# A change to a kernel

A Trainium2 kernel in raw Bass. Each change is traced through the code before it is run; then its result is given, and at the end why.

## The kernel

This version passes the check below. Parts that the changes do not touch are left out, as marked.

~~~python
from contextlib import ExitStack
import numpy as np
import concourse.bass as bass
from concourse import mybir
F32 = mybir.dt.float32
BF16 = mybir.dt.bfloat16
I32 = mybir.dt.int32
U32 = mybir.dt.uint32
ALU = mybir.AluOpType
ACT = mybir.ActivationFunctionType
AX = mybir.AxisListType
P = 128
EPS = 1e-5
MASKED = -1e30
ROUND = 1.5 * 2.0 ** 23
def decoder_layer(nc, x, ids, ctx_t, qkv_t, wo, gamma_beta, gate_t, w13_t, w2_lo_t, w2_hi_t, out):
    T, D = x.shape
    KD = D // P
    NT = T // P
    B = ids.shape[0]
    TB = NT // B
    S = T // B
    E2 = ctx_t.shape[2]
    VOCAB = 12500
    PER_EXPERT = VOCAB // E2
    E3 = gate_t.shape[2]
    TOPK = 2
    F3 = w13_t.shape[3] // 2
    F3R = F3 - P
    HALVES = 2
    BH = B // HALVES
    NT2H = T // P // HALVES + E2 - 1
    NT2 = HALVES * NT2H
    NT3 = TOPK * T // P + E3 - 1
    LOOP = 8
    FIRST = 6
    assert KD == 2 and TB == 2 and D == 256 and P < F3 <= 2 * P
    with ExitStack() as stack:
        def sb(name, shape, dt=F32):
            return stack.enter_context(nc.sbuf_tensor(name, shape, dt))
        def sem(name):
            return stack.enter_context(nc.semaphore(name))
        h2_dram = [nc.dram_tensor(f"h2_rows{h}", [T // HALVES, D], F32).ap() for h in range(HALVES)]
        y2_dram = nc.dram_tensor("y2_rows", [T + NT2 * P, D], F32).ap()
        h3_dram = nc.dram_tensor("h3_rows", [T, D], F32).ap()
        y3_dram = nc.dram_tensor("y3_rows", [TOPK * T + NT3 * P, D], F32).ap()
        bank = [stack.enter_context(nc.psum_tensor(f"bank{i}", [P, 512], F32)) for i in range(8)]
# ... lines 48 to 70 left out
        xh_sb = sb("xh_sb", [P, NT, D])
        x1_sb = sb("x1_sb", [P, NT, D])
        h2_sb = xn_sb
        x2_sb = x_sb
        h3_sb = h1_sb
        y2_sb = xh_sb
        y3_sb = sb("y3_sb", [P, TOPK, NT, D])
        out_sb = x1_sb
        NORMS = 4
        stats = sb("stats", [P, NORMS, NT, 6])
        meanvar = sb("meanvar", [P, NORMS, NT, 2])
        vareps = sb("vareps", [P, NORMS, NT])
        rstd = sb("rstd", [P, NORMS, NT])
        shift = sb("shift", [P, B])
        xnT_sb = sb("xnT_sb", [P, 2, KD, S])
        pT_sb = sb("pT_sb", [P, 2, KD, S])
# ... lines 87 to 92 left out
        class Routing:
            def __init__(self, tag, E, C, tiles):
# ... lines 95 to 125 left out
                self.s_table = sem(f"{tag}_s_table")
                self.s_ready = sem(f"{tag}_s_ready")
        R2 = Routing("r2", HALVES * E2, NT, NT2)
        half_first = sb("half_first", [P, NT])
        half_offset = sb("half_offset", [P, HALVES * E2])
        half_counted = sb("half_counted", [P, NT2])
        half_last = sb("half_last", [P, NT2])
        ntile_offset = sb("ntile_offset", [P, HALVES * E2])
        R3 = Routing("r3", E3, TOPK * NT, NT3)
        R2.psum, R2.psum_table = bank[7], bank[7][:, 64:64 + 3 * NT2]
        R2.rows, R3.rows = T // HALVES, T
        R3.psum, R3.psum_table = bank[4], bank[5][:, 0:3 * NT3]
# ... lines 138 to 170 left out
        s_var = [sem(f"s_var{n}") for n in range(NORMS)]
        s_rstd = [sem(f"s_rstd{n}") for n in range(NORMS)]
        s_norm = [sem(f"s_norm{n}") for n in range(NORMS)]
        s_xh = sem("s_xh")
        s_xnT = sem("s_xnT")
# ... lines 176 to 188 left out
        s_h2_out = [sem(f"s_h2_out{b}") for b in range(B)]
        s_y2_in = [sem(f"s_y2_in{b}") for b in range(B)]
        s_x2 = sem("s_x2")
        s_shift = sem("s_shift")
        s_norm3_act = sem("s_norm3_act")
        s_h3_out = sem("s_h3_out")
# ... lines 195 to 207 left out
        class ExpertBlock:
            def __init__(self, tag, routing, first_w, first_n, width, second_w, src, dst):
# ... lines 210 to 217 left out
                self.s_prod = sem(f"{tag}_prod")
                self.s_prodT = sem(f"{tag}_prodT")
                self.s_prodT_sb = sem(f"{tag}_prodT_sb")
                self.s_rest_sb = sem(f"{tag}_rest_sb")
                self.s_second = sem(f"{tag}_second")
                self.s_y = sem(f"{tag}_y")
                self.s_done = [sem(f"{tag}_done{m}") for m in range(4)]
            def scattered(self, eng, tiles):
                for m in range(4):
                    eng.wait_ge(self.s_done[m], 16 * len(range(m, tiles, 4)))
        X2 = ExpertBlock("x2", R2, ctx_sb, D, D, [ctx_sb[:, k] for k in range(KD)], h2_dram, y2_dram)
        X3 = ExpertBlock("x3", R3, w13_sb, 2 * F3, F3, [w2a_sb, w2b_sb], [h3_dram], y3_dram)
        def pipeline(eng, tiles, step, turn=lambda: None):
            def at(i):
                step(i, i % 4, i // 4, i)
            turns = (tiles - 1 - FIRST) // LOOP
            if turns < 2:
                turns = 0
            for i in range(FIRST):
                at(i)
            if turns:
                with eng.Fori(0, turns) as n:
                    turn()
                    for u in range(FIRST, FIRST + LOOP):
                        step(n * LOOP + u, u % 4, n * (LOOP // 4) + u // 4, None)
            turn()
            for i in range(FIRST + LOOP * turns, tiles + 2):
                at(i)
        block = stack.enter_context(nc.Block())
        @block.sync
        def _(sp):
            rows = x.rearrange("(c p) d -> p c d", p=P)
            for b in range(B):
                sp.dma_start(x_sb[:, b * TB:(b + 1) * TB, :], rows[:, b * TB:(b + 1) * TB, :]).then_inc(s_x[b], 16)
            sp.dma_start(ctx_sb[:, :, :, :], ctx_t).then_inc(s_ctx, 16)
            sp.dma_start(gate_sb[:, :, :], gate_t).then_inc(s_gate, 16)
            sp.dma_start(w13_sb[:, :, :, :], w13_t).then_inc(s_w13, 16)
            sp.dma_start(w2a_sb[:, :, :], w2_lo_t).then_inc(s_w2a, 16)
            sp.dma_start(w2b_sb[:, :, :], w2_hi_t).then_inc(s_w2b, 16)
            h3_rows = h3_dram.rearrange("(c p) d -> p c d", p=P)
            for b in range(B):
                sp.wait_ge(s_norm[2], TB * (b + 1))
                h2_rows = h2_dram[b // BH].rearrange("(c p) d -> p c d", p=P)
                sp.dma_start(h2_rows[:, b % BH * TB:(b % BH + 1) * TB, :], h2_sb[:, b * TB:(b + 1) * TB, :]).then_inc(s_h2_out[b], 16)
            y2_rows = y2_dram[0:T, :].rearrange("(c p) d -> p c d", p=P)
            for b in range(B):
                if b % BH == 0:
                    X2.scattered(sp, NT2H * (b // BH + 1))
                sp.dma_start(y2_sb[:, b * TB:(b + 1) * TB, :], y2_rows[:, b * TB:(b + 1) * TB, :]).then_inc(s_y2_in[b], 16)
            for b in range(B):
                sp.wait_ge(s_norm[3], b + 1)
                sp.wait_ge(s_norm3_act, b + 1)
                sp.dma_start(h3_rows[:, b * TB:(b + 1) * TB, :], h3_sb[:, b * TB:(b + 1) * TB, :]).then_inc(s_h3_out, 16)
            X3.scattered(sp, NT3)
            y3_rows = y3_dram[0:TOPK * T, :].rearrange("(k c p) d -> p k c d", k=TOPK, p=P)
# ... lines 273 to 281 left out
        def _(pool):
            pool.memset(ident[:, :], 0.0).then_inc(s_fill, 1)
            pool.memset(pow_half[:, :], -0.5).then_inc(s_fill, 1)
            pool.wait_ge(s_fill, 1)
            pool.affine_select(out=ident[:, :], in_=ident[:, :], compare_op=ALU.not_equal, fill=1.0, base=0,
                               pattern=[[-1, P]], channel_multiplier=1).then_inc(s_ident, 1)
            pool.memset(causal_bf[:, :], 0.0).then_inc(s_fill, 1)
            pool.memset(before_bf[:, :], 1.0).then_inc(s_fill, 1)
            pool.memset(ones_bf[:, :], 1.0).then_inc(s_fill, 1)
            pool.wait_ge(s_ident, 1)
            pool.tensor_copy(ident_bf[:, :], ident[:, :]).then_inc(s_const, 1)
            pool.wait_ge(s_fill, 5)
            pool.affine_select(out=causal_bf[:, :], in_=causal_bf[:, :], compare_op=ALU.is_ge, fill=MASKED, base=S - P,
                               pattern=[[-1, S]], channel_multiplier=1).then_inc(s_const, 1)
            pool.affine_select(out=before_bf[:, :], in_=before_bf[:, :], compare_op=ALU.is_gt, fill=0.0, base=0,
                               pattern=[[1, P]], channel_multiplier=-1).then_inc(s_const, 1)
            pool.iota(iota_slot[:, :], pattern=[[1, P]], base=0, channel_multiplier=0,
                      allow_small_or_imprecise_dtypes=True).then_inc(s_const, 1)
            pool.iota(iota_part[:, :], pattern=[[0, 1]], base=0, channel_multiplier=1,
                      allow_small_or_imprecise_dtypes=True).then_inc(s_const, 1)
            pool.iota(iota_col[:, :], pattern=[[1, TOPK * NT]], base=0, channel_multiplier=0,
                      allow_small_or_imprecise_dtypes=True).then_inc(s_const, 1)
            pool.iota(iota_bf[:, :], pattern=[[1, P]], base=0, channel_multiplier=0,
                      allow_small_or_imprecise_dtypes=True).then_inc(s_const, 1)
            for R in (R2, R3):
                pool.iota(R.spare[:, :], pattern=[[P, R.tiles]], base=R.C * P, channel_multiplier=1,
                          allow_small_or_imprecise_dtypes=True).then_inc(s_const, 1)
            def inverse_root(n, b):
                pool.wait_ge(s_var[n], b + 1)
                pool.tensor_tensor(rstd[:, n, b * TB:(b + 1) * TB], vareps[:, n, b * TB:(b + 1) * TB], pow_half[:, :],
                                   ALU.pow).then_inc(s_rstd[n], 1)
            def residual(b):
                pool.wait_ge(s_norm[0], TB * (b + 1))
                pool.tensor_tensor(xh_sb[:, b * TB:(b + 1) * TB, :], x_sb[:, b * TB:(b + 1) * TB, :],
                                   h1_sb[:, b * TB:(b + 1) * TB, :], ALU.add).then_inc(s_xh, 1)
            def half_ready(j):
                if j % NT2H == 0:
                    for b in range(BH):
                        pool.wait_ge(s_h2_out[j // NT2H * BH + b], 16)
            def route_by_slot(blk, start, ready=None):
                def gather(j):
                    if ready is not None:
                        ready(j)
                    if j >= 4:
                        pool.wait_ge(blk.s_rowsT, j - 3)
                    pool.indirect_dma_start(
                        out=rows_in[:, j % 4, :], out_offset=None, in_=blk.src[j * len(blk.src) // blk.tiles],
                        in_offset=bass.IndirectOffsetOnAxis(ap=blk.routing.src[:, j:j + 1].bitcast(U32), axis=0),
                    ).then_inc(blk.s_in[j % 4], 16)
                def scatter(j):
                    pool.wait_ge(blk.s_y, j + 1)
                    pool.indirect_dma_start(
                        out=blk.dst, in_=rows_out[:, j % 4, :], in_offset=None,
                        out_offset=bass.IndirectOffsetOnAxis(ap=blk.routing.dest[:, j:j + 1].bitcast(U32), axis=0),
                    ).then_inc(blk.s_done[j % 4], 16)
                if start:
                    for j in range(4):
                        gather(j)
                    return
                LAG = 3
                for j in range(blk.tiles + LAG):
                    if j + 4 < blk.tiles:
                        gather(j + 4)
                    if j >= LAG:
                        scatter(j - LAG)
            inverse_root(0, 0)
            inverse_root(0, 1)
            inverse_root(1, 0)
            inverse_root(0, 2)
            inverse_root(1, 1)
            residual(0)
            inverse_root(1, 2)
            residual(1)
            residual(2)
            for b in range(B):
                if b + 3 < B:
                    inverse_root(0, b + 3)
                if b == B - 1:
                    pool.wait_ge(R2.s_ready, 1)
                    route_by_slot(X2, True, half_ready)
                inverse_root(2, b)
                if b + 3 < B:
                    inverse_root(1, b + 3)
                    residual(b + 3)
            route_by_slot(X2, False, half_ready)
            for b in range(B):
                inverse_root(3, b)
            pool.wait_ge(s_h3_out, 16 * B)
            pool.wait_ge(R3.s_ready, 1)
            route_by_slot(X3, True)
            route_by_slot(X3, False)
        @block.vector
        def _(dve):
            for R in (R2, R3):
                dve.memset(R.carry[:, :], 1.0).then_inc(R.s_init, 1)
                dve.memset(R.goes_on[:, :, :], 1.0).then_inc(R.s_init, 1)
            dve.memset(half_first[:, :], 0.0).then_inc(R2.s_init, 1)
            dve.memset(half_offset[:, :], 0.0).then_inc(R2.s_init, 1)
            dve.memset(half_counted[:, :], 0.0).then_inc(R2.s_init, 1)
            dve.memset(half_last[:, :], float(E2 - 1)).then_inc(R2.s_init, 1)
            for R in (R2, R3):
                dve.wait_ge(R.s_init, 2)
                dve.memset(R.goes_on[:, :, 0:1], 0.0).then_inc(R.s_init, 1)
            dve.wait_ge(R2.s_init, 6)
            dve.memset(R2.carry[:, E2:E2 + 1], 0.0).then_inc(R2.s_init, 1)
            dve.memset(half_first[:, NT // 2:NT], float(E2)).then_inc(R2.s_init, 1)
            dve.memset(half_offset[:, E2:E2 + 1], float(NT2H)).then_inc(R2.s_init, 1)
            dve.memset(half_counted[:, NT2H:NT2], float(E2)).then_inc(R2.s_init, 1)
            dve.memset(half_last[:, NT2H:NT2], float(2 * E2 - 1)).then_inc(R2.s_init, 1)
            def moments(n, src, b):
                ts = range(b * TB, (b + 1) * TB)
                for t in ts:
                    dve.bn_stats(stats[:, n, t, :], src[:, t, :]).then_inc(s_stat[n], 1)
                for t in ts:
                    dve.wait_ge(s_stat[n], t + 1)
                    dve.bn_aggr(meanvar[:, n, t, :], stats[:, n, t, :]).then_inc(s_mv[n], 1)
                dve.wait_ge(s_mv[n], TB * (b + 1))
                dve.tensor_scalar(vareps[:, n, b * TB:(b + 1) * TB], meanvar[:, n, b * TB:(b + 1) * TB, 1], EPS, None,
                                  ALU.add).then_inc(s_var[n], 1)
            def normalise(n, dst, src, b):
                dve.wait_ge(s_rstd[n], b + 1)
                for t in range(b * TB, (b + 1) * TB):
                    dve.tensor_scalar(dst[:, t, :], src[:, t, :], meanvar[:, n, t, 0:1], rstd[:, n, t:t + 1],
                                      ALU.subtract, ALU.mult).then_inc(s_norm[n], 1)
            def norm_a(b):
                dve.wait_ge(s_x[b], 16)
                moments(0, x_sb, b)
            def norm_b(b):
                normalise(0, h1_sb, x_sb, b)
                dve.wait_ge(s_norm[0], TB * (b + 1))
                moments(1, h1_sb, b)
            def norm_c(b):
                normalise(1, xn_sb, h1_sb, b)
            def row_max(b):
                for i in range(TB):
                    t = b * TB + i
                    dve.wait_ge(s_score, t + 1)
                    dve.tensor_reduce(negmax[:, t:t + 1], bank[3 + i][:, 0:(i + 1) * P], AX.X, ALU.max,
                                      negate=True).then_inc(s_max, 1)
            def prob_transposed(b):
                dve.wait_ge(s_probT, b + 1)
                if b >= 2:
                    dve.wait_ge(s_attn, b - 1)
                dve.tensor_copy(probT_sb[:, b % 2, :, :], bank[5][:, 0:3 * P]).then_inc(s_probT_sb, 1)
                dve.wait_ge(s_exp, TB * (b + 1))
                dve.reciprocal(rowinv[:, b * TB:(b + 1) * TB], rowsum[:, b * TB:(b + 1) * TB]).then_inc(s_inv, 1)
            def attention_out(b):
                dve.wait_ge(s_attn, b + 1)
                dve.wait_ge(s_inv, b + 1)
                dve.wait_ge(s_xh, b + 1)
                for i in range(TB):
                    t = b * TB + i
                    dve.scalar_tensor_tensor(out=x1_sb[:, t, :], in0=bank[6][:, i * D:(i + 1) * D],
                                             scalar=rowinv[:, t:t + 1], in1=xh_sb[:, t, :], op0=ALU.mult,
                                             op1=ALU.add).then_inc(s_x1, 1)
                dve.wait_ge(s_x1, TB * (b + 1))
                moments(2, x1_sb, b)
            def token_experts():
                dve.wait_ge(s_idsT, 1)
                dve.wait_ge(R2.s_init, 12)
                for e in range(1, E2):
                    if e > 1:
                        dve.wait_ge(R2.s_step, e - 1)
                    dve.scalar_tensor_tensor(out=R2.expert[:, :], in0=bank[7][:, 0:NT], scalar=float(e * PER_EXPERT),
                                             in1=half_first[:, :] if e == 1 else R2.expert[:, :],
                                             op0=ALU.is_ge, op1=ALU.add).then_inc(R2.s_step, 1)
                dve.wait_ge(R2.s_step, E2 - 1)
            class Steps:
                def __init__(self, R, done):
                    self.R, self.n = R, done
                def step(self, ins):
                    self.n += 1
                    ins.then_inc(self.R.s_step, 1)
                def join(self):
                    dve.wait_ge(self.R.s_step, self.n)
            def slot_onehot(R):
                E, C = R.E, R.C
                dve.tensor_tensor(R.onehot[:, :, :], iota_slot[:, 0:E].rearrange("p (e o) -> p e o", o=1).to_broadcast([P, E, C]),
                                  R.expert[:, :].rearrange("p (o c) -> p o c", o=1).to_broadcast([P, E, C]),
                                  ALU.is_equal).then_inc(R.s_onehot, 1)
            def slot_ranks(R, done):
                own = Steps(R, done)
                step, join = own.step, own.join
                E, C, NTL = R.E, R.C, R.tiles
                dve.wait_ge(R.s_counts, 1)
                in_tile = R.psum[:, 0:E * C]
                totals = R.psum[:, 256:256 + E * C]
                flat = lambda a: a[:, :, :].rearrange("p e c -> p (e c)")
                step(dve.tensor_tensor_scan(flat(R.cum), flat(R.goes_on), totals, 0.0, ALU.mult, ALU.add))
                join()
                step(dve.tensor_tensor(flat(R.rank), flat(R.cum), totals, ALU.subtract))
                step(dve.tensor_scalar(R.ntile_x[:, :], R.cum[:, :, C - 1], 1.0 / P, (P - 1) / (2.0 * P), ALU.mult, ALU.add))
                join()
                step(dve.tensor_tensor(flat(R.rank), flat(R.rank), in_tile, ALU.add))
                step(dve.tensor_scalar(R.ntile[:, :], R.ntile_x[:, :], ROUND, -ROUND, ALU.add, ALU.add))
                join()
                widths = R.ntile
                if R is R2:
                    widths = ntile_offset
                    step(dve.tensor_tensor(widths[:, :], R.ntile[:, :], half_offset[:, :], ALU.add))
                    join()
                step(dve.tensor_tensor_scan(R.end[:, :], R.carry[:, :], widths[:, :], 0.0, ALU.mult, ALU.add))
                join()
                step(dve.tensor_tensor(R.start[:, :], R.end[:, :], R.ntile[:, :], ALU.subtract))
                step(dve.tensor_tensor(R.past[:, :, :],
                                       iota_slot[:, 0:NTL].rearrange("p (j o) -> p j o", o=1).to_broadcast([P, NTL, E]),
                                       R.end[:, :].rearrange("p (o e) -> p o e", o=1).to_broadcast([P, NTL, E]), ALU.is_ge))
                join()
                step(dve.scalar_tensor_tensor(out=R.rank[:, :, :],
                                              in0=R.start[:, :].rearrange("p (e o) -> p e o", o=1).to_broadcast([P, E, C]),
                                              scalar=float(P), in1=R.rank[:, :, :], op0=ALU.mult, op1=ALU.add))
                step(dve.tensor_reduce(R.tile_f[:, :], R.past[:, :, :], AX.X, ALU.add))
                join()
                step(dve.tensor_tensor(R.rank[:, :, :], R.rank[:, :, :], R.onehot[:, :, :], ALU.mult))
                if R is R2:
                    step(dve.tensor_tensor(R.tile_f[:, :], R.tile_f[:, :], half_last[:, :], ALU.min))
                    join()
                    step(dve.tensor_tensor(R.tile_expert[:, :], R.tile_f[:, :], half_counted[:, :], ALU.subtract))
                else:
                    step(dve.tensor_scalar(R.tile_expert[:, :], R.tile_f[:, :], float(E - 1), None, ALU.min))
                    join()
                step(dve.tensor_reduce(R.slot[:, :], R.rank[:, :, :].rearrange("p e c -> p c e"), AX.X, ALU.add))
                join()
                step(dve.tensor_scalar(R.tile_x[:, :], R.slot[:, :], 1.0 / P, -(P - 1) / (2.0 * P), ALU.mult, ALU.add))
                return own.n
            def slot_rows(R, done):
                own = Steps(R, done)
                step, join = own.step, own.join
                C, NTL = R.C, R.tiles
                join()
                step(dve.tensor_scalar(R.tile_of[:, :], R.tile_x[:, :], ROUND, -ROUND, ALU.add, ALU.add))
                join()
                step(dve.tensor_tensor(R.at_tile[:, :, 2, :],
                                       iota_slot[:, 0:NTL].rearrange("p (o j) -> p o j", o=1).to_broadcast([P, C, NTL]),
                                       R.tile_of[:, :].rearrange("p (c o) -> p c o", o=1).to_broadcast([P, C, NTL]),
                                       ALU.is_equal))
                step(dve.scalar_tensor_tensor(out=R.row_of[:, :], in0=R.tile_of[:, :], scalar=float(-P), in1=R.slot[:, :],
                                              op0=ALU.mult, op1=ALU.add))
                join()
                step(dve.tensor_scalar(R.at_tile[:, :, 0, :], R.at_tile[:, :, 2, :], iota_part[:, 0:1], None, ALU.mult))
                step(dve.tensor_tensor(R.at_tile[:, :, 1, :], R.at_tile[:, :, 2, :],
                                       iota_col[:, 0:C].rearrange("p (c o) -> p c o", o=1).to_broadcast([P, C, NTL]),
                                       ALU.mult))
                for c in range(C):
                    dve.tensor_scalar(R.at_row[:, c, :], iota_bf[:, :], R.row_of[:, c:c + 1], None,
                                      ALU.is_equal).then_inc(R.s_rows, 1)
                return own.n
            def slot_tables(R, done):
                own = Steps(R, done)
                step, join = own.step, own.join
                dve.wait_ge(R.s_table, 1)
                step(dve.tensor_copy(R.table[:, :, :], R.psum_table))
                join()
                step(dve.scalar_tensor_tensor(out=R.dest_f[:, :], in0=R.table[:, 1, :], scalar=float(P),
                                              in1=R.table[:, 0, :], op0=ALU.mult, op1=ALU.add))
                step(dve.scalar_tensor_tensor(out=R.unused[:, :], in0=R.table[:, 2, :], scalar=0.0, in1=R.spare[:, :],
                                              op0=ALU.is_equal, op1=ALU.mult))
                join()
                step(dve.tensor_tensor(R.dest[:, :], R.dest_f[:, :], R.unused[:, :], ALU.add))
                join()
                dve.tensor_scalar(R.src[:, :], R.dest[:, :], R.rows - 1, None, ALU.bitwise_and).then_inc(R.s_ready, 1)
            def expert_vector(blk):
                factor0 = blk.first_n - blk.width
                def step(i, m, q, known):
                    def rows_transposed(j, mj):
                        dve.wait_ge(blk.s_rowsT, j + 1)
                        if known is None or known >= 1:
                            dve.wait_ge(blk.s_first, j - 1)
                        dve.tensor_copy(rowsT[:, mj % 2, :, :], bank[mj % 2][:, 0:D]).then_inc(blk.s_rowsT_sb, 1)
                    if known == 0:
                        dve.wait_ge(blk.s_rowsT, 1)
                        dve.tensor_copy(rowsT[:, 0, :, :], bank[0][:, 0:D]).then_inc(blk.s_rowsT_sb, 1)
                    if known is None or known + 1 < blk.tiles:
                        rows_transposed(i + 1, m + 1)
                    if blk is X3 and (known is None or 2 <= known):
                        dve.wait_ge(blk.s_prodT, i - 1)
                        if known is None or known >= 4:
                            dve.wait_ge(blk.s_second, i - 3)
                        dve.tensor_copy(prodT[0:F3R, m % 2, 1, :], bank[m % 2][0:F3R, D:D + P]).then_inc(blk.s_rest_sb, 1)
                    if known is None or known < blk.tiles:
                        dve.wait_ge(blk.s_silu, i + 1)
                        if known is None or known >= 2:
                            dve.wait_ge(blk.s_prodT, i - 1)
                        dve.tensor_tensor(prod_sb[:, m % 2, 0:blk.width], silu_sb[:, m % 2, 0:blk.width],
                                          bank[2 + m % 2][:, factor0:factor0 + blk.width], ALU.mult).then_inc(blk.s_prod, 1)
                pipeline(dve, blk.tiles, step)
            norm_a(0)
            norm_a(1)
            norm_b(0)
            dve.wait_ge(s_ids, 16)
            dve.tensor_copy(ids_f[:, :], ids_sb[:, :]).then_inc(s_idsf, 1)
            norm_a(2)
            norm_b(1)
            norm_c(0)
            token_experts()
            dve.wait_ge(s_const, 9)
            slot_onehot(R2)
            norm_b(2)
            norm_c(1)
            n = slot_ranks(R2, E2 - 1)
            for b in range(B):
                row_max(b)
                if b + 2 < B:
                    norm_c(b + 2)
                prob_transposed(b)
                if b + 3 < B:
                    norm_a(b + 3)
                if b == 0:
                    n = slot_rows(R2, n)
                attention_out(b)
                if b == 0:
                    slot_tables(R2, n)
                if b + 3 < B:
                    norm_b(b + 3)
                normalise(2, h2_sb, x1_sb, b)
            expert_vector(X2)
            def best_two(t):
                dve.wait_ge(s_logit, t + 1)
                lg = bank[2 + t % 2][:, 0:E3]
                dve.max(top_val[:, t, :], lg).then_inc(s_max8, 1)
                dve.wait_ge(s_max8, t + 1)
                dve.max_index(top_idx[:, t, :], top_val[:, t, :], lg).then_inc(s_idx8, 1)
            def second_residual(b):
                dve.wait_ge(s_y2_in[b], 16)
                dve.tensor_tensor(x2_sb[:, b * TB:(b + 1) * TB, :], x1_sb[:, b * TB:(b + 1) * TB, :],
                                  y2_sb[:, b * TB:(b + 1) * TB, :], ALU.add).then_inc(s_x2, 1)
                dve.wait_ge(s_x2, b + 1)
                moments(3, x2_sb, b)
            second_residual(0)
            for b in range(B):
                if b + 1 < B:
                    second_residual(b + 1)
                t = b * TB
                dve.wait_ge(s_rstd[3], b + 1)
                dve.scalar_tensor_tensor(out=shift[:, b:b + 1], in0=meanvar[:, 3, t + 1, 0:1], scalar=-1.0,
                                         in1=rstd[:, 3, t + 1:t + 2], op0=ALU.mult, op1=ALU.mult).then_inc(s_shift, 1)
                dve.tensor_scalar(h3_sb[:, t, :], x2_sb[:, t, :], meanvar[:, 3, t, 0:1], rstd[:, 3, t:t + 1],
                                  ALU.subtract, ALU.mult).then_inc(s_norm[3], 1)
                if b >= 1:
                    best_two(TB * b - 2)
                    best_two(TB * b - 1)
            best_two(NT - 2)
            best_two(NT - 1)
            dve.wait_ge(s_idx8, NT)
            dve.tensor_copy(R3.expert[:, :].rearrange("p (k t) -> p t k", k=TOPK), top_idx[:, :, 0:TOPK]).then_inc(R3.s_step, 1)
            dve.tensor_tensor(gap[:, :], top_val[:, :, 0], top_val[:, :, 1], ALU.subtract).then_inc(s_gap, 1)
            dve.wait_ge(R3.s_init, 3)
            dve.wait_ge(R3.s_step, 1)
            slot_onehot(R3)
            slot_tables(R3, slot_rows(R3, slot_ranks(R3, 1)))
            expert_vector(X3)
            for b in range(B):
                ts = range(b * TB, (b + 1) * TB)
                dve.wait_ge(s_y3_in[b], 16 * TOPK)
                if b == 0:
                    dve.wait_ge(s_topw, TOPK)
                for t in ts:
                    dve.scalar_tensor_tensor(out=out_sb[:, t, :], in0=y3_sb[:, 0, t, :], scalar=top_w[:, 0, t:t + 1],
                                             in1=x2_sb[:, t, :], op0=ALU.mult, op1=ALU.add).then_inc(s_mix, 1)
                for t in ts:
                    dve.wait_ge(s_mix, t + 1)
                    dve.scalar_tensor_tensor(out=out_sb[:, t, :], in0=y3_sb[:, 1, t, :], scalar=top_w[:, 1, t:t + 1],
                                             in1=out_sb[:, t, :], op0=ALU.mult, op1=ALU.add).then_inc(s_sum, 1)
        @block.scalar
        def _(act):
# ... lines 647 to 653 left out
            def xn_transposed(b):
                act.wait_ge(s_xnT, b + 1)
                if b == 0:
                    act.wait_ge(s_gb, 16)
                if b >= 2:
                    act.wait_ge(s_score, TB * (b - 1))
                for k in range(KD):
                    act.activation(xnT_sb[:, b % 2, k, :], bank[0][:, k * S:(k + 1) * S], ACT.Identity,
                                   bias=gb_sb[:, 1, k:k + 1], scale=gb_sb[:, 0, k:k + 1]).then_inc(s_xnT_sb, 1)
            def projected_keys(b):
                act.wait_ge(s_pT, b + 1)
                if b >= 2:
                    act.wait_ge(s_score, TB * (b - 1))
                act.activation(pT_sb[:, b % 2, :, :], bank[1][:, :], ACT.Copy, scale=float(D) ** -0.5).then_inc(s_pT_sb, 1)
            def projected_values(b):
                act.wait_ge(s_vv, b + 1)
                if b >= 2:
                    act.wait_ge(s_attn, b - 1)
                act.activation(vv_sb[:, b % 2, :, :], bank[2][:, :], ACT.Copy).then_inc(s_vv_sb, 1)
            def exponentials(b):
                for i in range(TB):
                    t = b * TB + i
                    act.wait_ge(s_max, t + 1)
                    if b >= 2 and i == 0:
                        act.wait_ge(s_probT, b - 1)
                    act.activation(prob_sb[:, b % 2, i, 0:(i + 1) * P], bank[3 + i][:, 0:(i + 1) * P],
                                   ACT.Exp, bias=negmax[:, t:t + 1], accum_out=rowsum[:, t:t + 1]).then_inc(s_exp, 1)
# ... lines 681 to 693 left out
            def expert_scalar(blk):
                def step(i, m, q, known):
                    if known is None or known >= 2:
                        act.wait_ge(blk.s_prodT, i - 1)
                        if known is None or known >= 4:
                            act.wait_ge(blk.s_second, i - 3)
                        n = D if blk is X2 else P
                        act.activation(prodT[:, m % 2, 0:n // P, :], bank[4 + m % 2][:, 0:n], ACT.Copy).then_inc(blk.s_prodT_sb, 1)
                    if known is None or known < blk.tiles:
                        act.wait_ge(blk.s_first, i + 1)
                        if known is None or known >= 2:
                            act.wait_ge(blk.s_prod, i - 1)
                        act.activation(silu_sb[:, m % 2, 0:blk.width], bank[2 + m % 2][:, 0:blk.width], ACT.Silu).then_inc(blk.s_silu, 1)
                    if known is None or known >= 2:
                        act.wait_ge(blk.s_second, i - 1)
                        if known is None or known >= 6:
                            act.wait_ge(blk.s_done[(m + 2) % 4], (q - (1 if m < 2 else 0)) * 16)
                        act.activation(rows_out[:, (m + 2) % 4, :], bank[6 + m % 2][:, 0:D], ACT.Copy).then_inc(blk.s_y, 1)
                pipeline(act, blk.tiles, step)
            expert_scalar(X2)
            for t in range(NT):
                if t % TB == 0:
                    b = t // TB
                    act.wait_ge(s_shift, b + 1)
                    act.activation(h3_sb[:, t + 1, :], x2_sb[:, t + 1, :], ACT.Identity, bias=shift[:, b:b + 1],
                                   scale=rstd[:, 3, t + 1:t + 2]).then_inc(s_norm3_act, 1)
                act.wait_ge(s_h3T, t + 1)
                if t >= 2:
# ... lines 722 to 728 left out
        def _(pe):
            def product(dst, lhs, rhs, signal=None):
                for k, (a, c) in enumerate(zip(lhs, rhs)):
                    ins = pe.matmul(dst, a, c, start=(k == 0), stop=(k == len(lhs) - 1))
                if signal is not None:
                    ins.then_inc(signal, 1)
            def cols(a, k):
                return a[:, k * P:(k + 1) * P]
# ... lines 737 to 740 left out
            def value_output_weights():
                pe.wait_ge(s_wv, 16)
                pe.wait_ge(s_wo, 16)
                for i in range(KD):
                    product(bank[4][:, i * D:(i + 1) * D], [cols(qkv_sb[:, 2, k, :], i) for k in range(KD)],
                            [wo_sb[:, k, :] for k in range(KD)], s_vo if i == KD - 1 else None)
            def transpose_xn(b):
                pe.wait_ge(s_norm[1], TB * (b + 1))
                if b == 0:
                    pe.wait_ge(s_ident, 1)
                else:
                    pe.wait_ge(s_xnT_sb, KD * b)
                for k in range(KD):
                    for i in range(TB):
                        ins = pe.transpose(bank[0][:, k * S + i * P:k * S + (i + 1) * P], cols(xn_sb[:, b * TB + i, :], k), ident[:, :])
                ins.then_inc(s_xnT, 1)
            def project_keys(b):
                xT = xnT_sb[:, b % 2]
                pe.wait_ge(s_xnT_sb, KD * (b + 1))
                if b == 0:
                    pe.wait_ge(s_qk_sb, 1)
                else:
                    pe.wait_ge(s_pT_sb, b)
                for j in range(KD):
                    product(bank[1][:, j * S:(j + 1) * S], [cols(qk_sb[:, k, :], j) for k in range(KD)],
                            [xT[:, k, :] for k in range(KD)], s_pT if j == KD - 1 else None)
            def project_values(b):
                xT = xnT_sb[:, b % 2]
                if b == 0:
                    pe.wait_ge(s_vo_sb, 1)
                else:
                    pe.wait_ge(s_vv_sb, b)
                for i in range(TB):
                    product(bank[2][:, i * D:(i + 1) * D], [cols(xT[:, k, :], i) for k in range(KD)],
                            [vo_sb[:, k, :] for k in range(KD)], s_vv if i == TB - 1 else None)
            def scores(b):
                xT, pT = xnT_sb[:, b % 2], pT_sb[:, b % 2]
                pe.wait_ge(s_pT_sb, b + 1)
                if b == 0:
                    pe.wait_ge(s_const, 2)
                if b >= 1:
                    pe.wait_ge(s_exp, TB * b)
                for i in range(TB):
                    n = (i + 1) * P
                    dst = bank[3 + i]
                    pe.matmul(dst[:, 0:n], ident_bf[:, :], causal_bf[:, S - n:S], start=True, stop=False)
                    for k in range(KD):
                        ins = pe.matmul(dst[:, 0:n], cols(pT[:, k, :], i), xT[:, k, 0:n], start=False,
                                        stop=(k == KD - 1))
                    ins.then_inc(s_score, 1)
            def transpose_probs(b):
                pe.wait_ge(s_exp, TB * (b + 1))
                if b >= 1:
                    pe.wait_ge(s_probT_sb, b)
                for n, (i, j) in enumerate(((0, 0), (1, 0), (1, 1))):
                    ins = pe.transpose(bank[5][:, n * P:(n + 1) * P], cols(prob_sb[:, b % 2, i, :], j), ident[:, :])
                ins.then_inc(s_probT, 1)
            def attend(b):
                pe.wait_ge(s_probT_sb, b + 1)
                pe.wait_ge(s_vv_sb, b + 1)
                if b >= 1:
                    pe.wait_ge(s_x1, TB * b)
                vv, pT = vv_sb[:, b % 2], probT_sb[:, b % 2]
                product(bank[6][:, 0:D], [pT[:, 0, :]], [vv[:, 0, :]])
                product(bank[6][:, D:2 * D], [pT[:, 1, :], pT[:, 2, :]], [vv[:, 0, :], vv[:, 1, :]], s_attn)
            def slot_counts(R):
                pe.wait_ge(R.s_onehot, 1)
                flat = R.onehot[:, :, :].rearrange("p e c -> p (e c)")
                pe.matmul(R.psum[:, 0:R.E * R.C], before_bf[:, :], flat, start=True, stop=True)
                pe.matmul(R.psum[:, 256:256 + R.E * R.C], ones_bf[:, :], flat, start=True, stop=True).then_inc(R.s_counts, 1)
            def slot_table(R):
                for c in range(R.C):
                    pe.wait_ge(R.s_rows, c + 1)
                    ins = pe.matmul(R.psum_table, R.at_row[:, c, :], R.at_tile[:, c, :, :].rearrange("p a j -> p (a j)"),
                                    start=(c == 0), stop=(c == R.C - 1))
                ins.then_inc(R.s_table, 1)
            def expert_tensor(blk):
                experts = blk.routing.tile_expert
                loaded = {}
                def load_expert(j):
                    return pe.value_load(experts[0:1, bass.ds(j, 1)], min_val=0, max_val=blk.first_w.shape[2] - 1)
                def rows_transpose(j, m, q, known):
                    pe.wait_ge(blk.s_in[m % 4], q * 16)
                    if known is None or known >= 2:
                        pe.wait_ge(blk.s_rowsT_sb, j - 1)
                    if blk is X3 and (known is None or known >= 4):
                        pe.wait_ge(blk.s_rest_sb, j - 3)
                    for k in range(KD):
                        ins = pe.transpose(bank[m % 2][:, k * P:(k + 1) * P], cols(rows_in[:, m % 4, :], k), ident[:, :])
                    ins.then_inc(blk.s_rowsT, 1)
                def step(i, m, q, known):
                    if known is None or known < blk.tiles:
                        loaded[2] = load_expert(i)
                    if 0 not in loaded and (known is None or known >= 2):
                        loaded[0] = load_expert(i - 2)
                    if known == 0:
                        rows_transpose(0, 0, 1, 0)
                    if known is None or known >= 2:
                        pe.wait_ge(blk.s_prod, i - 1)
                        if known is None or known >= 4:
                            pe.wait_ge(blk.s_prodT_sb, i - 3)
                            if blk is X3:
                                pe.wait_ge(blk.s_rest_sb, i - 3)
                        src, dst = prod_sb[:, m % 2], bank[4 + m % 2]
                        pe.transpose(dst[:, 0:P], src[:, 0:P], ident[:, :])
                        if blk is X2:
                            rest = dst[:, P:2 * P]
                        else:
                            rest = bank[m % 2][0:blk.width - P, D:D + P]
                            if known is None or known < blk.tiles:
                                pe.wait_ge(blk.s_rowsT_sb, i + 1)
                        pe.transpose(rest, src[:, P:blk.width], ident[:, :]).then_inc(blk.s_prodT, 1)
                    if known is None or known + 1 < blk.tiles:
                        rows_transpose(i + 1, (m + 1) % 4, q + (2 if m == 3 else 1), None if known is None else known + 1)
                    if known is None or known < blk.tiles:
                        e = loaded[2]
                        pe.wait_ge(blk.s_rowsT_sb, i + 1)
                        if known is None or known >= 2:
                            pe.wait_ge(blk.s_prod, i - 1)
                        product(bank[2 + m % 2][:, 0:blk.first_n], [rowsT[:, m % 2, k, :] for k in range(KD)],
                                [blk.first_w[:, k, bass.ds(e, 1), :] for k in range(KD)], blk.s_first)
                    if known is None or known >= 2:
                        e = loaded[0]
                        pe.wait_ge(blk.s_prodT_sb, i - 1)
                        if blk is X3:
                            pe.wait_ge(blk.s_rest_sb, i - 1)
                        if known is None or known >= 4:
                            pe.wait_ge(blk.s_y, i - 3)
                        rest = blk.width - P
                        product(bank[6 + m % 2][:, 0:D], [prodT[:, m % 2, 0, :], prodT[0:rest, m % 2, 1, :]],
                                [blk.second_w[0][:, bass.ds(e, 1), :], blk.second_w[1][:, bass.ds(e, 1), :]], blk.s_second)
                    fresh = {k - 1: v for k, v in loaded.items() if k > 0}
                    loaded.clear()
                    loaded.update(fresh)
                def turn():
                    loaded.clear()
                pipeline(pe, blk.tiles, step, turn)
            transpose_xn(0)
            pe.wait_ge(s_idsf, 1)
            pe.transpose(bank[7][:, 0:NT], ids_f[:, :], ident[0:NT, 0:NT]).then_inc(s_idsT, 1)
            value_output_weights()
            project_keys(0)
            transpose_xn(1)
            project_values(0)
            pe.wait_ge(s_const, 3)
            slot_counts(R2)
            scores(0)
            for b in range(B):
                if b + 1 < B:
                    project_keys(b + 1)
                transpose_probs(b)
                if b + 2 < B:
                    transpose_xn(b + 2)
                if b + 1 < B:
                    project_values(b + 1)
                attend(b)
                if b == 0:
                    slot_table(R2)
                if b + 1 < B:
                    scores(b + 1)
            pe.wait_ge(s_ctx, 16)
            pe.wait_ge(R2.s_ready, 1)
            expert_tensor(X2)
            def gate(t):
                if t == 0:
                    pe.wait_ge(s_gate, 16)
                pe.wait_ge(s_h3T_sb, t + 1)
                if t >= 2:
                    pe.wait_ge(s_idx8, t - 1)
                product(bank[2 + t % 2][:, 0:E3], [h3T_sb[:, t % 2, k, :] for k in range(KD)],
                        [gate_sb[:, k, :] for k in range(KD)], s_logit)
            for t in range(NT):
                pe.wait_ge(s_norm[3] if t % TB == 0 else s_norm3_act, t // TB + 1)
                if t >= 2:
                    pe.wait_ge(s_h3T_sb, t - 1)
                for k in range(KD):
                    ins = pe.transpose(bank[t % 2][:, k * P:(k + 1) * P], cols(h3_sb[:, t, :], k), ident[:, :])
                ins.then_inc(s_h3T, 1)
                if t >= 1:
                    gate(t - 1)
            gate(NT - 1)
            slot_counts(R3)
            slot_table(R3)
            for s in (s_w13, s_w2a, s_w2b):
                pe.wait_ge(s, 16)
            pe.wait_ge(R3.s_ready, 1)
            expert_tensor(X3)
def build(nc, args):
    decoder_layer(nc, *args)
def kernel(**inputs):
    import concourse.bacc as _bacc
    from concourse import mybir as _mybir
    from concourse.bass_utils import run_bass_kernel_spmd as _run
    a = {k: np.asarray(v) for k, v in inputs.items()}
    x = a["x"]
    T, D = x.shape[0] * x.shape[1], x.shape[2]
    KD = D // P
    ctx, qkv, wo = a["ctx_2048"], a["L0_attn_qkv"], a["L0_attn_o_proj"]
    w1, w2, w3, gate = a["L0_ffn_w1"], a["L0_ffn_w2"], a["L0_ffn_w3"], a["L0_ffn_gate_w"]
    E2, E3 = ctx.shape[0], gate.shape[0]
    laid = {
        "x": x.reshape(T, D),
# ... lines 943 to 946 left out
        "gamma_beta": np.stack([a["L0_attn_gamma"], a["L0_attn_beta"]]).reshape(2, KD, P).transpose(2, 0, 1),
        "gate_t": gate.reshape(E3, KD, P).transpose(2, 1, 0),
        "w13_t": np.concatenate([w1, w3], axis=1).reshape(E3, -1, KD, P).transpose(3, 2, 0, 1),
        "w2_lo_t": w2[:, :, 0:P].transpose(2, 0, 1),
        "w2_hi_t": w2[:, :, P:].transpose(2, 0, 1),
    }
    nc = _bacc.Bacc("TRN2", target_bir_lowering=False, num_devices=1)
    arrays, args = {}, []
    for name, v in laid.items():
        v = np.ascontiguousarray(v)
        arrays[f"in_{name}"] = v
        args.append(nc.dram_tensor(f"in_{name}", v.shape, _mybir.dt.from_np(v.dtype), kind="ExternalInput").ap())
    args.append(nc.dram_tensor("out_rows", [T, D], _mybir.dt.float32, kind="ExternalOutput").ap())
# ... lines 960 to 963 left out
~~~

## The check

Each version is built for the chip and then run in the instruction-level simulator with its race detector on. The run must end, and the outputs must be finite and agree with the reference within bounds. A version can fail by a data race, a semaphore race, a deadlock, NaN or inf, wrong values, a read of memory that it has not written, or a refusal by the build. The simulator fills memory that was never written with NaN and refuses most reads of bytes that still belong to an earlier tile.

## Change 1, to the kernel above

~~~diff
--- before.py
+++ after.py
@@ -236,7 +236,7 @@
             for i in range(FIRST):
                 at(i)
             if turns:
-                with eng.Fori(0, turns) as n:
+                with nc.Fori(0, turns, engines=(eng.engine,), hint_back_edge=True) as n:
                     turn()
                     for u in range(FIRST, FIRST + LOOP):
                         step(n * LOOP + u, u % 4, n * (LOOP // 4) + u // 4, None)
@@ -318,7 +318,7 @@
                 if j % NT2H == 0:
                     for b in range(BH):
                         pool.wait_ge(s_h2_out[j // NT2H * BH + b], 16)
-            def route_by_slot(blk, start, ready=None):
+            def route_by_slot(blk, start, ready=None, between=lambda j: None):
                 def gather(j):
                     if ready is not None:
                         ready(j)
@@ -344,6 +344,7 @@
                         gather(j + 4)
                     if j >= LAG:
                         scatter(j - LAG)
+                    between(j - LAG)
             inverse_root(0, 0)
             inverse_root(0, 1)
             inverse_root(1, 0)
@@ -354,17 +355,20 @@
             residual(1)
             residual(2)
             for b in range(B):
+                if b >= 1:
+                    inverse_root(2, b - 1)
                 if b + 3 < B:
                     inverse_root(0, b + 3)
-                if b == B - 1:
-                    pool.wait_ge(R2.s_ready, 1)
-                    route_by_slot(X2, True, half_ready)
-                inverse_root(2, b)
-                if b + 3 < B:
                     inverse_root(1, b + 3)
                     residual(b + 3)
-            route_by_slot(X2, False, half_ready)
-            for b in range(B):
+            pool.wait_ge(R2.s_ready, 1)
+            route_by_slot(X2, True, half_ready)
+            inverse_root(2, B - 1)
+            def first_half_roots(j):
+                if NT2 - 3 <= j < NT2 - 3 + BH:
+                    inverse_root(3, j - (NT2 - 3))
+            route_by_slot(X2, False, half_ready, first_half_roots)
+            for b in range(BH, B):
                 inverse_root(3, b)
             pool.wait_ge(s_h3_out, 16 * B)
             pool.wait_ge(R3.s_ready, 1)
@@ -540,7 +544,7 @@
                 step(dve.tensor_tensor(R.dest[:, :], R.dest_f[:, :], R.unused[:, :], ALU.add))
                 join()
                 dve.tensor_scalar(R.src[:, :], R.dest[:, :], R.rows - 1, None, ALU.bitwise_and).then_inc(R.s_ready, 1)
-            def expert_vector(blk):
+            def expert_vector(blk, after=lambda i: None):
                 factor0 = blk.first_n - blk.width
                 def step(i, m, q, known):
                     def rows_transposed(j, mj):
@@ -564,6 +568,7 @@
                             dve.wait_ge(blk.s_prodT, i - 1)
                         dve.tensor_tensor(prod_sb[:, m % 2, 0:blk.width], silu_sb[:, m % 2, 0:blk.width],
                                           bank[2 + m % 2][:, factor0:factor0 + blk.width], ALU.mult).then_inc(blk.s_prod, 1)
+                    after(known)
                 pipeline(dve, blk.tiles, step)
             norm_a(0)
             norm_a(1)
@@ -581,47 +586,56 @@
             n = slot_ranks(R2, E2 - 1)
             for b in range(B):
                 row_max(b)
+                if b >= 1:
+                    attention_out(b - 1)
                 if b + 2 < B:
                     norm_c(b + 2)
                 prob_transposed(b)
                 if b + 3 < B:
                     norm_a(b + 3)
-                if b == 0:
                     n = slot_rows(R2, n)
-                attention_out(b)
-                if b == 0:
+                if b >= 1:
+                    normalise(2, h2_sb, x1_sb, b - 1)
+                if b == 1:
                     slot_tables(R2, n)
                 if b + 3 < B:
                     norm_b(b + 3)
-                normalise(2, h2_sb, x1_sb, b)
-            expert_vector(X2)
+            attention_out(B - 1)
+            normalise(2, h2_sb, x1_sb, B - 1)
+            def second_residual(b):
+                dve.wait_ge(s_y2_in[b], 16)
+                dve.tensor_tensor(x2_sb[:, b * TB:(b + 1) * TB, :], x1_sb[:, b * TB:(b + 1) * TB, :],
+                                  y2_sb[:, b * TB:(b + 1) * TB, :], ALU.add).then_inc(s_x2, 1)
+                dve.wait_ge(s_x2, b + 1)
+                moments(3, x2_sb, b)
+            def second_norm(b):
+                t = b * TB
+                dve.wait_ge(s_rstd[3], b + 1)
+                dve.scalar_tensor_tensor(out=shift[:, b:b + 1], in0=meanvar[:, 3, t + 1, 0:1], scalar=-1.0,
+                                         in1=rstd[:, 3, t + 1:t + 2], op0=ALU.mult, op1=ALU.mult).then_inc(s_shift, 1)
+                dve.tensor_scalar(h3_sb[:, t, :], x2_sb[:, t, :], meanvar[:, 3, t, 0:1], rstd[:, 3, t:t + 1],
+                                  ALU.subtract, ALU.mult).then_inc(s_norm[3], 1)
             def best_two(t):
                 dve.wait_ge(s_logit, t + 1)
                 lg = bank[2 + t % 2][:, 0:E3]
                 dve.max(top_val[:, t, :], lg).then_inc(s_max8, 1)
                 dve.wait_ge(s_max8, t + 1)
                 dve.max_index(top_idx[:, t, :], top_val[:, t, :], lg).then_inc(s_idx8, 1)
-            def second_residual(b):
-                dve.wait_ge(s_y2_in[b], 16)
-                dve.tensor_tensor(x2_sb[:, b * TB:(b + 1) * TB, :], x1_sb[:, b * TB:(b + 1) * TB, :],
-                                  y2_sb[:, b * TB:(b + 1) * TB, :], ALU.add).then_inc(s_x2, 1)
-                dve.wait_ge(s_x2, b + 1)
-                moments(3, x2_sb, b)
-            second_residual(0)
-            for b in range(B):
-                if b + 1 < B:
-                    second_residual(b + 1)
-                t = b * TB
-                dve.wait_ge(s_rstd[3], b + 1)
-                dve.scalar_tensor_tensor(out=shift[:, b:b + 1], in0=meanvar[:, 3, t + 1, 0:1], scalar=-1.0,
-                                         in1=rstd[:, 3, t + 1:t + 2], op0=ALU.mult, op1=ALU.mult).then_inc(s_shift, 1)
-                dve.tensor_scalar(h3_sb[:, t, :], x2_sb[:, t, :], meanvar[:, 3, t, 0:1], rstd[:, 3, t:t + 1],
-                                  ALU.subtract, ALU.mult).then_inc(s_norm[3], 1)
-                if b >= 1:
-                    best_two(TB * b - 2)
-                    best_two(TB * b - 1)
-            best_two(NT - 2)
-            best_two(NT - 1)
+            def first_half(i):
+                n = i - (NT2 - 2)
+                if 0 <= n < BH:
+                    second_residual(n)
+                if BH <= n < 2 * BH:
+                    second_norm(n - BH)
+            expert_vector(X2, first_half)
+            for t in range(NT // 2):
+                best_two(t)
+            for b in range(BH, B):
+                second_residual(b)
+            for b in range(BH, B):
+                second_norm(b)
+            for t in range(NT // 2, NT):
+                best_two(t)
             dve.wait_ge(s_idx8, NT)
             dve.tensor_copy(R3.expert[:, :].rearrange("p (k t) -> p t k", k=TOPK), top_idx[:, :, 0:TOPK]).then_inc(R3.s_step, 1)
             dve.tensor_tensor(gap[:, :], top_val[:, :, 0], top_val[:, :, 1], ALU.subtract).then_inc(s_gap, 1)
@@ -893,11 +907,10 @@
                     transpose_xn(b + 2)
                 if b + 1 < B:
                     project_values(b + 1)
+                    scores(b + 1)
                 attend(b)
                 if b == 0:
                     slot_table(R2)
-                if b + 1 < B:
-                    scores(b + 1)
             pe.wait_ge(s_ctx, 16)
             pe.wait_ge(R2.s_ready, 1)
             expert_tensor(X2)
~~~

### Trace

1. The diff, in order.
 - `pipeline`: the loop becomes `nc.Fori(0, turns, engines=(eng.engine,), hint_back_edge=True)`.
 - Pool: `route_by_slot` gets `between(j - LAG)`. `inverse_root(2, b - 1)` moves to the top of iteration b, and `inverse_root(1, b + 3)` and `residual(b + 3)` move earlier. The start gathers and `inverse_root(2, B - 1)` follow the loop. `inverse_root(3, 0..BH-1)` runs inside the X2 routing (s_var[3], s_rstd[3]).
 - Vector: `expert_vector` gets `after(known)`. `attention_out` and `normalise(2, ...)` lag by one block (banks 6, s_attn, s_x1, s_norm[2]). `slot_rows` sits under `if b + 3 < B`, and `slot_tables` runs at b == 1.
 - Vector: the second norm is split into halves. First-half `second_residual` and `second_norm` run inside X2, then `best_two` for t < NT // 2, then the other half, then the remaining `best_two`.
 - PE: `scores(b + 1)` moves before `attend(b)` (banks 3, 4, 6).

2. Sizes. B is not printed. `R2.psum_table` starts at column 64, and the one-hot product spans 2 * E2 * NT columns. `first_half` reaches at most known = NT2 + 1, so n is at most 3, and 2 * BH must be at most 4 for every value to run. B = 4, NT = 8, E2 = 4, NT2H = 7, NT2 = 14 fit this and are used below. These are inferred numbers; later steps note where they matter.

3. Does `slot_rows` run more than once? With B = 4, `b + 3 < B` holds only at b = 0, so it runs once, as before. `slot_tables` at b = 1 gets that n, and its first wait is `R.s_table >= 1`, signalled by `slot_table(R2)` in PE iteration 0. It closes for this size.

4. `after(known)` must not receive None. X2 has 14 tiles: turns = (14 - 1 - 6) // 8 = 0, so every known is an integer. X3 takes the default lambda. The new `nc.Fori` arguments are a builder matter that no printed line decides.

5. PE, `scores(1)` before `attend(0)`. It waits for s_pT_sb >= 2 and s_exp >= 2. `row_max(0)` feeds the exponentials and needs nothing from attend. `scores` writes banks 3 and 4, whose readers are covered by s_exp. `project_values(1)` still precedes `scores(1)`, so ACT's reuse guard for xnT_sb on s_score still covers both of these readers. ACT's call order is partly left out (681 to 693) and is not guessed.

6. Vector, lagged `attention_out`. At b = 1: `row_max(1)` needs s_score >= 4, given by `scores(1)`. Then `attention_out(0)` needs s_attn >= 1, s_inv >= 1 and s_xh >= 1, all supplied by PE's `attend(0)`, `prob_transposed(0)` and Pool's `residual(0)`. `attend(1)` waits s_x1 >= 2, which these two instructions give, so bank 6 is not overwritten early. At b = 3 the same holds with `attention_out(2)`, s_attn >= 3. The last, `attention_out(3)`, follows the loop. h2_sb aliases xn_sb; block b - 1 is rewritten after `prob_transposed(b)` waited s_probT >= b + 1, behind `transpose_xn(b - 1)` in PE order, and the Trainium skill's TensorE page states that matmuls complete in program order.

7. Pool before X2. Roots (2,0), (2,1), (2,2) come at b = 1, 2, 3, each needing s_var[2] >= 1, 2, 3 from `attention_out(0..2)`. Vector waits s_rstd[2] only afterwards. Then R2.s_ready (set at vector b = 1), gathers 0 to 3 with s_h2_out[0] and [1] (blocks normalised at b = 1, 2), then root (2,3), which `normalise(2, ..., 3)` awaits. Gather 7 is later, at j = 3, so s_h2_out[3] is not demanded too early. No cycle.

8. X2 tail. Vector known = 12 calls `second_residual(0)`, waiting s_y2_in[0]; SP needs s_done >= 32, 32, 32, 16 for tiles 0 to 6. Scatter 6 is at Pool j = 9 and needs s_y >= 7, from ACT step 8. Known = 13 calls `second_residual(1)`. Pool at j = 14 does scatter 11 (s_y >= 12, ACT step 13), then root (3,0), waiting s_var[3] >= 1. At j = 15, scatter 12 needs s_y >= 13 (ACT step 14, product 12 already made), then root (3,1). Vector known = 14 and 15 call `second_norm(0)` and `second_norm(1)`, waiting s_rstd[3] >= 1 and >= 2. Both are met without further vector work, so this interleaving drains.

9. State after `expert_vector(X2, first_half)`: each `second_norm` increments s_norm[3] once, by the h3_sb `tensor_scalar`, so s_norm[3] = 2. s_shift = 2, so ACT can raise s_norm3_act to 2.

10. Next, vector runs `for t in range(NT // 2): best_two(t)`, t = 0, 1, 2, 3, each with `dve.wait_ge(s_logit, t + 1)`. Who raises s_logit? Only PE's `gate(t)`, and PE's loop is not in the diff:
 - t = 0: waits s_norm[3] >= 1, transposes.
 - t = 1: waits s_norm3_act >= 1, transposes, `gate(0)`.
 - t = 2: waits s_norm[3] >= 2, transposes, `gate(1)`.
 - t = 3: waits s_norm3_act >= 2, transposes, `gate(2)`; s_logit = 3.
 - t = 4: `pe.wait_ge(s_norm[3] ..., t // TB + 1)`, that is s_norm[3] >= 3, before `if t >= 1: gate(t - 1)`.
 `best_two(0..2)` complete with s_logit = 3. `best_two(3)` needs s_logit >= 4, hence `gate(3)`, which PE issues only in iteration 4.

11. Can s_norm[3] reach 3 otherwise? `second_norm(2)` is the only source, and it stands after `best_two(3)` and the two `second_residual` calls in the vector stream. Vector instructions are strict FIFO. ACT's part raises s_norm3_act, not s_norm[3], and for block 2 it waits s_shift >= 3, also from `second_norm(2)`. The old code had `second_norm(b)`'s body before `best_two(TB * b - 2)` and `best_two(TB * b - 1)`, so PE was always one block ahead; that order went with the removed block.

12. Does the cycle depend on B? `gate(NT // 2 - 1)` always needs PE's t = NT // 2, which waits s_norm[3] >= BH + 1, while vector has given at most BH. The cycle holds for any B; a larger B would only get stuck sooner.

13. Remaining places: Pool's roots (3,2), (3,3) wait s_var[3] >= 3 and >= 4 and hang behind it; SP waits s_norm[3] >= 3. Both are consequences. No unordered access was found before this point.

14. Forecast: vector stands at s_logit >= 4 and PE at s_norm[3] >= 3, each needing the other's next instruction, on every schedule. This is a certain hang, ahead of the only open matters, the `nc.Fori` arguments and the hidden ACT order.

Verdict before the run: it deadlocks (chance of passing: 3 in 100).

### Result

The version deadlocked.

~~~text
DeadlockException: Deadlock detected!
simulate(): machine quiescent with 20 timeline(s) still parked — deadlock:
  core 0 I-1443: parked on SemWait { wait: SyncWait { sync_type: semaphore, id: 179, ant_name: Some("s_shift"), wait_mode: sem_ge_imm, wait_value: Some(3), wait_reg: None }, receive_overhead_ns: 8 }
  core 0 I-2425: parked on SemWait { wait: SyncWait { sync_type: semaphore, id: 154, ant_name: Some("s_norm3"), wait_mode: sem_ge_imm, wait_value: Some(3), wait_reg: None }, receive_overhead_ns: 12 }
  core 0 I-288: parked on SemWait { wait: SyncWait { sync_type: semaphore, id: 146, ant_name: Some("s_var3"), wait_mode: sem_ge_imm, wait_value: Some(3), wait_reg: None }, receive_overhead_ns: 35 }
  core 0 I-88: parked on SemWait { wait: SyncWait { sync_type: semaphore, id: 154, ant_name: Some("s_norm3"), wait_mode: sem_ge_imm, wait_value: Some(3), wait_reg: None }, receive_overhead_ns: 0 }
  core 0 I-907: parked on SemWait { wait: SyncWait { sync_type: semaphore, id: 184, ant_name: Some("s_logit"), wait_mode: sem_ge_imm, wait_value: Some(4), wait_reg: None }, receive_overhead_ns: 7 }
[cut]
~~~

## Trying a fix

Steps 10 and 11: `s_logit` 4 is `best_two(3)`; `s_norm3` 3 is PE and SP; `s_shift` 3 and `s_var3` 3 are ACT and Pool behind it; the rest is cut. `best_two(NT // 2 - 1)` must follow the second-half `second_norm` calls.

~~~diff
--- before.py
+++ after.py
@@ -629,5 +629,5 @@
                     second_norm(n - BH)
             expert_vector(X2, first_half)
-            for t in range(NT // 2):
+            for t in range(NT // 2 - 1):
                 best_two(t)
             for b in range(BH, B):
@@ -635,5 +635,5 @@
             for b in range(BH, B):
                 second_norm(b)
-            for t in range(NT // 2, NT):
+            for t in range(NT // 2 - 1, NT):
                 best_two(t)
             dve.wait_ge(s_idx8, NT)
~~~

With NT = 8, `best_two(0..2)` need only `gate(0..2)`, which PE issues by t = 3. Vector then raises `s_norm[3]` to 4; PE passes t = 4 and issues `gate(3)`. `gate(4)` needs `s_idx8` >= 3, already given, and `gate(5)` needs 4, from `best_two(3)`. Order and counts of `best_two` are kept. The risk left is a fault hidden behind the hang, mainly in the left-out ACT lines; it seems small. Chance of passing: 91 in 100.

The patched version passed the check.

The run confirms that the moved `best_two(3)` cures the fault and that the hang hid no second fault that the check finds; the patched version was not run on a chip. The try's "must follow the second-half `second_norm` calls" asks too much: `second_norm(2)` alone gives `s_norm[3]` >= 3, so between it and `second_norm(3)` would also do. The patch gives up `best_two(3)` ahead of the second-half residuals, which wait on `s_y2_in`.

## Why change 1 failed

Each queue runs its waits in program order, so a wait must not stand ahead of the increment that its supplier needs first; the rule is in the code. In the first passing kernel the second norm of block b stood before `best_two(TB * b - 2)`, so PE was always supplied. A chip would hang as well, since these are ordinary semaphore waits that nothing else can satisfy (not run).

The trace in hindsight. The forecast was right, and steps 10 and 11 decided it. Step 12 holds for every B that the kernel can take: `h2_dram[b // BH]` has only `HALVES` entries, so B must be even, and `norm_a(2)` runs unconditionally, so B must be more than 2. Step 2 guessed B, E2 and NT2; the message settles NT = 8, hence B = 4 with TB = 2, while E2 = 4 and NT2 = 14 stay unconfirmed by it. Steps 7 and 8 rest on those sizes in part. The two matters that step 14 left open, the `nc.Fori` arguments and the hidden ACT order, did no harm: the patched version keeps both and passed.

To carry over. When a change regroups one engine's work into parts, check that no wait in an earlier part needs a lagged instruction which the other engine issues only after a wait on a later part.
